# A change to a kernel

A Trainium2 kernel in raw Bass. Each change is traced through the code before it is run; then its result is given, and at the end why.

## The inputs

The reference program's inputs, by name, type and shape:

~~~text
x: float32 [2, 1024, 256]
cond_256: float32 [2, 64]
mask_SxS_bk1: bool [1024, 1024]
L0_cond_rms_w: float32 [256]
L0_cond_wg_W: float32 [256, 8]
L0_cond_wg_b: float32 [8]
L0_cond_gg_W: float32 [64, 8]
L0_cond_gg_b: float32 [8]
L0_cond_W1: float32 [8, 256, 512]
L0_cond_b1: float32 [8, 512]
L0_cond_W2: float32 [8, 512, 512]
L0_cond_b2: float32 [8, 512]
L0_cond_W3: float32 [8, 512, 256]
L0_cond_b3: float32 [8, 256]
L0_attn_Wqkv: float32 [256, 768]
L0_attn_bqkv: float32 [768]
L0_attn_Wg: float32 [256, 682]
L0_attn_bg: float32 [682]
L0_attn_Wu: float32 [256, 682]
L0_attn_bu: float32 [682]
L0_attn_Wd: float32 [682, 256]
L0_attn_bd: float32 [256]
L0_attn_g1: float32 [256]
L0_attn_b1: float32 [256]
L0_attn_g2: float32 [256]
L0_attn_b2: float32 [256]
L0_cond2_Wq: float32 [256, 256]
L0_cond2_Wk: float32 [256, 256]
L0_cond2_Wv: float32 [256, 256]
L0_cond2_Wo: float32 [256, 256]
L0_cond2_rms_scale: float32 [256]
L0_cond2_Wc: float32 [512, 64]
L0_cond2_bc: float32 [512]
L0_ffn_gate_w: float32 [16, 256]
L0_ffn_w_gate: float32 [16, 256, 128]
L0_ffn_w_up: float32 [16, 256, 128]
L0_ffn_w_down: float32 [16, 128, 256]
L0_ffn_sw_gate: float32 [256, 128]
L0_ffn_sw_up: float32 [256, 128]
L0_ffn_sw_down: float32 [128, 256]
~~~

## The kernel

This version passes the check below. Parts that the changes do not touch are left out, as marked.

~~~python
from contextlib import ExitStack
import concourse.bass as bass
from concourse import mybir
ALU = mybir.AluOpType
ACT = mybir.ActivationFunctionType
F32 = mybir.dt.float32
F32R = mybir.dt.float32r
BF16 = mybir.dt.bfloat16
I32 = mybir.dt.int32
U32 = mybir.dt.uint32
U8 = mybir.dt.uint8
AX = mybir.AxisListType
P = 128
GT = 512
ET = 256
PASSES = ((0, 0), (0, 1), (1, 0))
MASKED = -1e30
class Chain:
    def __init__(self, eng, sem):
        self.eng, self.sem, self.base, self.k = eng, sem, 0, 0
    def on(self, eng):
        self.eng = eng
        return self
    def link(self, ins):
        self.k += 1
        ins.then_inc(self.sem, 1)
        self.eng.wait_ge(self.sem, self.base + self.k)
def adaln_block(nc, d, out):
    T, D = d["x"].shape
    B = d["cond"].shape[0]
    S = T // B
    C = d["cond"].shape[1]
    NT, KC, G = T // P, D // P, T // GT
    TG = GT // P
    NB = NT // B
    E1, _, M1 = d["W1"].shape
    MC = M1 // P
    F = d["Wg"].shape[1]
    FC = -(-F // P)
    FR = F - (FC - 1) * P
    E2, _, H2 = d["w_gate"].shape
    HD = 16
    NH = D // HD
    HC = NH // KC
    VW = HD + 2
    LW = D + 2
    QT = S // P
    with ExitStack() as ctx:
        def sem(name):
            return ctx.enter_context(nc.semaphore(name))
        def sb(name, shape, dt=F32):
            return ctx.enter_context(nc.sbuf_tensor(name, shape, dt))
        psum = ctx.enter_context(nc.psum_tensor("psum", [P, 8, GT], F32))
# ... lines 54 to 59 left out
        TILES = 2 * T // ET + 2 * (E1 - 2) + 2
        LONG = (TILES + T // ET) * ET
        x_rows = nc.dram_tensor("x_rows", [LONG, D], F32, kind="Internal").ap()
        y_rows = nc.dram_tensor("y_rows", [LONG, D], F32, kind="Internal").ap()
# ... lines 64 to 75 left out
                def _(pe):
                    for u in range(KC * G):
                        k, g = u % KC, u // KC
                        if u >= 4:
                            pe.wait_ge(lo_done, n0 + u - 3)
                        for j in range(TG):
                            t = pe.transpose(ps[u % 4][:, j * P:(j + 1) * P],
                                             src[:, g * TG + j, k * P:(k + 1) * P], ident[:, :])
                        t.then_inc(turned, 1)
                @block.scalar
                def _(act):
                    for u in range(KC * G):
                        k, g = u % KC, u // KC
                        act.wait_ge(turned, n0 + u + 1)
                        act.activation(act_hi[:, k, g * GT:(g + 1) * GT], ps[u % 4][:, :],
                                       ACT.Copy).then_inc(hi_done, 1)
                @block.vector
                def _(dve):
                    for u in range(KC * G):
                        k, g = u % KC, u // KC
                        sl = slice(g * GT, (g + 1) * GT)
                        dve.wait_ge(hi_done, n0 + u + 1)
                        dve.tensor_tensor(act_lo[:, k, sl], ps[u % 4][:, :], act_hi[:, k, sl],
                                          ALU.subtract).then_inc(lo_done, 1)
        def norm_rows(chain, act_req, act_ack, n_done, var_ap, tmp, eps, scale=1.0):
            chain.link(chain.eng.tensor_scalar(tmp, var_ap, scale, eps, ALU.mult, ALU.add))
            chain.eng.tensor_copy(tmp, tmp).then_inc(act_req, 1)
            chain.eng.wait_ge(act_ack, n_done)
            chain.link(chain.eng.reciprocal(tmp, tmp))
        def stage_gate1():
            loaded, tok_in, w_in = [sem(f"g1_xT{g}") for g in range(G)], sem("g1_x"), sem("g1_w")
# ... lines 107 to 112 left out
            with ExitStack() as st:
                def sbl(name, shape, dt=F32):
                    return st.enter_context(nc.sbuf_tensor(name, shape, dt))
# ... lines 116 to 141 left out
                def _(sp):
# ... lines 143 to 151 left out
                    sp.wait_ge(idn, 8)
                    rows = x_rows[0:TILES * ET, :].rearrange("(p n) d -> p n d", p=P)
                    part = TILES * ET // P // 4
                    for n in range(4):
                        sp.dma_start(rows[:, n * part:(n + 1) * part, :],
                                     zero[:, :].unsqueeze(1).to_broadcast([P, part, D])).then_inc(filled, 16)
                @block.gpsimd
                def _(pool):
# ... lines 160 to 179 left out
                    for i in range(NT):
                        for n in range(2):
                            pool.indirect_dma_start(
                                out=x_rows, out_offset=bass.IndirectOffsetOnAxis(ap=place[:, i, n:n + 1], axis=0),
                                in_=xk[:, i, :], in_offset=None).then_inc(scattered, 16)
                    pool.wait_ge(scattered, 16 * 2 * NT)
                @block.scalar
                def _(act):
                    act.dma_start(xk[:, :, :], x_tok).then_inc(tok_in, 16)
                    act.wait_ge(tok_in, 16)
                    for i in range(NT):
                        if i:
                            act.wait_ge(sq, i)
                        act.activation(junk[:, :], xk[:, i, :], ACT.Square,
                                       accum_out=ss[:, i:i + 1]).then_inc(sq, 1)
                    act.wait_ge(root_in, 1)
                    act.activation(r[:, :], r[:, :], ACT.Sqrt).then_inc(root, 1)
                    act.wait_ge(ein, 1)
                    act.activation(w8[:, :, :], z[:, :, :], ACT.Exp).then_inc(eout, 1)
# ... lines 199 to 220 left out
                    ch.link(dve.tensor_tensor(z[:, :, :], ps[0][:, 0:NT * E1].rearrange("p (i e) -> p i e", i=NT),
                                              r[:, :].unsqueeze(2).to_broadcast([P, NT, E1]), ALU.mult))
                    for b in range(B):
                        ch.link(dve.tensor_tensor(z[:, b * NB:(b + 1) * NB, :], z[:, b * NB:(b + 1) * NB, :],
                                                  bb[:, b, :].unsqueeze(1).to_broadcast([P, NB, E1]), ALU.add))
                    ch.link(dve.tensor_reduce(mx[:, :], z[:, :, :], AX.X, ALU.max))
                    dve.tensor_tensor(z[:, :, :], z[:, :, :], mx[:, :].unsqueeze(2).to_broadcast([P, NT, E1]),
                                      ALU.subtract).then_inc(ein, 1)
                    dve.wait_ge(eout, 1)
                    ch.link(dve.tensor_reduce(sm[:, :], w8[:, :, :], AX.X, ALU.add))
                    ch.link(dve.reciprocal(sm[:, :], sm[:, :]))
                    ch.link(dve.tensor_tensor(w8[:, :, :], w8[:, :, :],
                                              sm[:, :].unsqueeze(2).to_broadcast([P, NT, E1]), ALU.mult))
                    for i in range(NT):
                        last = dve.max(top[:, i, :], w8[:, i, :])
                    ch.link(last)
                    for i in range(NT):
                        last = dve.max_index(idx[:, i, :], top[:, i, :], w8[:, i, :])
                    ch.link(last)
                    ch.link(dve.tensor_copy(idf[:, :, :], idx[:, :, :]))
                    dve.wait_ge(idn, 3)
                    dve.wait_ge(idn, 10)
                    for n in range(2):
                        ch.link(dve.tensor_tensor(oh[n][:, :, :], io[:, :].unsqueeze(1).to_broadcast([P, NT, E1]),
                                                  idf[:, :, n:n + 1].to_broadcast([P, NT, E1]), ALU.is_equal))
                    ch.link(dve.tensor_tensor(sel[:, :, :], oh[0][:, :, :], oh[1][:, :, :], ALU.add))
                    dve.tensor_reduce(selsum[:, :], sel[:, :, :].rearrange("p i e -> p e i"), AX.X,
                                      ALU.add).then_inc(selected, 1)
                    dve.wait_ge(ranked, 1)
                    ch.link(dve.tensor_copy(cnt[:, :], ps[2][:, NT * E1:(NT + 1) * E1]))
                    ch.link(dve.tensor_tensor(cmp_[:, :, :], cnt[:, :].unsqueeze(2).to_broadcast([P, E1, T // ET]),
                                              thr[:, :].unsqueeze(1).to_broadcast([P, E1, T // ET]), ALU.is_gt))
                    ch.link(dve.tensor_reduce(nt[:, :], cmp_[:, :, :], AX.X, ALU.add))
                    ch.link(dve.tensor_scalar(nt[:, :], nt[:, :], 2.0, None, ALU.max))
                    ch.link(dve.tensor_tensor(tri8[:, :, :], tri8[:, :, :],
                                              nt[:, :].unsqueeze(1).to_broadcast([P, E1, E1]), ALU.mult))
                    ch.link(dve.tensor_reduce(bt[:, :], tri8[:, :, :], AX.X, ALU.add))
                    ch.link(dve.tensor_copy(tiles[:, 0, :], nt[:, :]))
                    ch.link(dve.tensor_copy(tiles[:, 1, :], bt[:, :]))
                    ch.link(dve.tensor_reduce(sm[:, 0:1], nt[:, :], AX.X, ALU.add))
                    ch.link(dve.tensor_scalar(tiles[:, 2, 0:1], sm[:, 0:1], -1.0, float(LONG // ET - 1),
                                              ALU.mult, ALU.add))
                    ch.link(dve.tensor_scalar(bt[:, :], bt[:, :], float(ET), float(ET), ALU.mult, ALU.add))
                    ch.link(dve.tensor_tensor(pos[:, :, :], ps[2][:, 0:NT * E1].rearrange("p (i e) -> p i e", i=NT),
                                              bt[:, :].unsqueeze(1).to_broadcast([P, NT, E1]), ALU.add))
                    for n in range(2):
                        ch.link(dve.tensor_tensor(oh[n][:, :, :], oh[n][:, :, :], pos[:, :, :], ALU.mult))
                        ch.link(dve.tensor_reduce(pf[:, :, n], oh[n][:, :, :], AX.X, ALU.add))
                    dve.tensor_copy(place[:, :, :], pf[:, :, :]).then_inc(placed, 1)
                @block.tensor
                def _(pe):
                    pe.wait_ge(wready, 2)
                    for b in range(B):
                        last = pe.matmul(ps[1][:, b * E1:(b + 1) * E1], cTb[:, b, :], gg[:, :], start=True, stop=True)
                    last.then_inc(cbias, 1)
                    w2 = (wgh, wgl)
                    for i in range(NT):
                        if i % TG == 0:
                            pe.wait_ge(asplit, i // TG + 1)
                        for n, (k, (a, b)) in enumerate((k, p) for k in range(KC) for p in PASSES):
                            last = pe.matmul(ps[0][:, i * E1:(i + 1) * E1], actT[a][:, k, i * P:(i + 1) * P],
                                             w2[b][:, k, :], start=n == 0, stop=n == 3 * KC - 1)
                    last.then_inc(logit, 1)
                    pe.wait_ge(selected, 1)
                    pe.matmul(ps[2][:, 0:NT * E1], tri[:, :], sel[:, :, :].rearrange("p i e -> p (i e)"),
                              start=True, stop=False)
                    for k in range(1, NT):
                        pe.matmul(ps[2][:, k * E1:NT * E1], ones[:, :],
                                  sel[:, 0:NT - k, :].rearrange("p i e -> p (i e)"), start=False, stop=k == NT - 1)
                    pe.matmul(ps[2][:, NT * E1:(NT + 1) * E1], ones[:, :], selsum[:, :],
                              start=False, stop=True, skip_group_check=True).then_inc(ranked, 1)
        def stage_experts1():
            win, wsp = [sem(f"e1_win{n}") for n in range(3)], sem("e1_wsplit")
            wch = sem("e1_dve")
            xin, xturned, xhi, xsp = sem("e1_xin"), sem("e1_xturned"), sem("e1_xhi"), sem("e1_xsplit")
            h_ps, evac, h_hi, h_s = sem("e1_hps"), sem("e1_evac"), sem("e1_hhi"), sem("e1_hsplit")
            o_ps, o_add, stored, zeroed = sem("e1_ops"), sem("e1_oadd"), sem("e1_stored"), sem("e1_zeroed")
            unused = sem("e1_unused")
            O2, O3 = KC * M1, KC * M1 + MC * M1
            NW = O3 + MC * D
            PARTS = ((0, O2, KC), (O2, O3, MC), (O3, NW, MC))
            CH = 2 * MC
            CP = CH // 2
            TT = ET // P
            assert TT * D == GT and 2 * ET == GT and KC * ET == GT
            with ExitStack() as st:
                def sbl(name, shape, dt=F32):
                    return st.enter_context(nc.sbuf_tensor(name, shape, dt))
                raw = sbl("e1_raw", [P, NW])
                w = [[sbl(f"e1_w{p}{h}", [P, NW], F32R) for h in "hl"] for p in range(2)]
                h1 = [sbl(f"e1_h1{h}", [P, MC, ET], F32R) for h in "hl"]
                h2 = [sbl(f"e1_h2{h}", [P, MC, ET], F32R) for h in "hl"]
                u = sbl("e1_u", [P, CP, 2, ET])
                xg, xs = sbl("e1_xg", [P, TT, D]), [sbl(f"e1_xs{h}", [P, KC, ET], F32R) for h in "hl"]
                yo, nobody = sbl("e1_yo", [P, TT, D]), sbl("e1_nobody", [P, TT, D])
                rawb, bias = sbl("e1_rawb", [P, 2, MC]), sbl("e1_bias", [P, 2, 2, MC])
                rawb3, bias3 = sbl("e1_rawb3", [P, D]), sbl("e1_bias3", [P, 2, D])
                block = st.enter_context(nc.Block())
                def experts(eng, between, step):
                    def turn(t, last):
                        for par in range(2):
                            e = bass.ds(2 * t + par, 1)
                            count = eng.value_load(tiles[0:1, 0, e], min_val=2, max_val=T // ET)
                            first = eng.value_load(tiles[0:1, 1, e], min_val=0, max_val=TILES - 3)
                            step(first, par, 1 - par, (t, par, last))
                            between(t, par, last)
                            with eng.Fori(1, count) as i:
                                step(first + i, par, par, None)
                    with eng.Fori(0, E1 // 2 - 1) as t:
                        turn(t, False)
                    turn(E1 // 2 - 1, True)
                    count = eng.value_load(tiles[0:1, 0, E1 - 1:E1], min_val=2, max_val=T // ET)
                    first = eng.value_load(tiles[0:1, 1, E1 - 1:E1], min_val=0, max_val=TILES - 3)
                    return first + count
                rows = lambda v, n: v.rearrange("(n j p) d -> p n j d", p=P, j=TT)[:, bass.ds(n, 1), :, :]
                tile4 = lambda v: v[:, :, :].unsqueeze(1)
                @block.sync
                def _(sp):
                    def load_weights(e):
                        for n, (name, (o, o_end, c)) in enumerate(zip(("W1", "W2", "W3"), PARTS)):
                            src = d[name].rearrange("e (c p) n -> p e c n", p=P)[:, bass.ds(e, 1), :, :]
                            sp.dma_start(raw[:, o:o_end].rearrange("p (a c n) -> p a c n", a=1, c=c),
                                         src).then_inc(win[n], 16)
                            if n == 0:
                                for m in range(2):
                                    sp.dma_start(rawb[:, m:m + 1, :],
                                                 d[f"b{m + 1}_cols"][:, bass.ds(e, 1), :]).then_inc(win[n], 16)
                            if n == 2:
                                sp.dma_start(rawb3[:, :], d["b3"].rearrange("e d -> (e d)")[bass.ds(e * D, D)]
                                             .partition_broadcast(P)).then_inc(win[n], 16)
                    def load_rows(n):
                        sp.dma_start(tile4(xg), rows(x_rows, n)).then_inc(xin, 16)
                    def store_rows(n):
                        sp.wait_ge(o_add, n + 2)
                        sp.dma_start(rows(y_rows, n), tile4(yo)).then_inc(stored, 16)
                    def step(n, par, par3, _):
                        sp.wait_ge(xturned, n + 1)
                        load_rows(n + 2)
                        store_rows(n)
                    def between(t, par, last):
                        if last:
                            return
                        e = 2 * t + par
                        sp.wait_ge(wsp, 3 * (e + 2))
                        load_weights(e + 2)
                    load_weights(0)
                    load_rows(1)
                    sp.wait_ge(wsp, 3)
                    load_weights(1)
                    n = experts(sp, between, step)
                    store_rows(n)
                @block.tensor
                def _(pe):
                    def turn_rows(n):
                        pe.wait_ge(xin, (n + 1) * 16)
                        for k in range(KC):
                            for j in range(TT):
                                last = pe.transpose(ps[5][:, k * ET + j * P:k * ET + (j + 1) * P],
                                                    xg[:, j, k * P:(k + 1) * P], ident[:, :])
                        last.then_inc(xturned, 1)
                    def hidden(wt, o, kc, src, n, half):
                        for m in range(MC):
                            c = half * MC + m
                            if m % 2 == 0:
                                pe.wait_ge(evac, n * CH + c + 2)
                            bank = ps[c // 2][:, (c % 2) * ET:(c % 2 + 1) * ET]
                            for k in range(kc):
                                if half and m == 0 and k % 2 == 0:
                                    pe.wait_ge(h_s, (n + 1) * CP + k // 2 + 1)
                                for i, (a, b) in enumerate(PASSES):
                                    last = pe.matmul(bank, wt[a][:, o + k * M1 + m * P:o + k * M1 + (m + 1) * P],
                                                     src[b][:, k, :], start=k + i == 0, stop=k == kc - 1 and i == 2)
                            last.then_inc(h_ps, 1)
                    def layer3(wt, n):
                        pe.wait_ge(h_s, (n + 1) * CP)
                        pe.wait_ge(o_add, n + 1)
                        for j in range(TT):
                            for i, (k, (a, b)) in enumerate((k, p) for k in range(MC) for p in PASSES):
                                last = pe.matmul(ps[4][:, j * D:(j + 1) * D], h2[a][:, k, j * P:(j + 1) * P],
                                                 wt[b][:, O3 + k * D:O3 + (k + 1) * D],
                                                 start=i == 0, stop=i == 3 * MC - 1)
                        last.then_inc(o_ps, 1)
                    def step(n, par, par3, at):
                        if at is not None:
                            pe.wait_ge(wsp, (2 * at[0] + at[1] + 1) * 3)
                        pe.wait_ge(xsp, n + 1)
                        hidden(w[par], 0, KC, xs, n, 0)
                        layer3(w[par3], n)
                        turn_rows(n + 1)
                        hidden(w[par], O2, MC, h1, n, 1)
                    turn_rows(0)
                    pe.wait_ge(zeroed, 5)
                    n = experts(pe, lambda *_: None, step)
                    layer3(w[1], n)
                @block.scalar
                def _(act):
                    act.nop().then_inc(evac, CH)
                    def rows_hi(n):
                        act.wait_ge(xturned, n + 1)
                        act.activation(xs[0][:, :, :], ps[5][:, :].rearrange("p (k t) -> p k t", k=KC),
                                       ACT.Copy).then_inc(xhi, 1)
                    def step(n, par, par3, at):
                        if at is not None:
                            act.wait_ge(wsp, (2 * at[0] + at[1] + 1) * 3)
                        for c in range(CH):
                            if c == MC:
                                rows_hi(n + 1)
                            if c % 2 == 0:
                                act.wait_ge(h_ps, n * CH + c + 2)
                                act.wait_ge(h_s, n * CP + c // 2 + 1)
                            act.activation(u[:, c // 2, c % 2, :], ps[c // 2][:, (c % 2) * ET:(c % 2 + 1) * ET],
                                           ACT.Relu, bias=bias[:, par, c // MC, c % MC:c % MC + 1]).then_inc(evac, 1)
                    rows_hi(0)
                    experts(act, lambda *_: None, step)
                @block.gpsimd
                def _(pool):
                    for v in (h2[0][:, :, :], h2[1][:, :, :], w[1][0][:, O3:NW], w[1][1][:, O3:NW]):
                        pool.memset(v.bitcast(F32), 0.0).then_inc(zeroed, 1)
                    pool.memset(bias3[:, 1, :], 0.0).then_inc(zeroed, 1)
                    pool.nop().then_inc(h_s, CP)
                    pool.memset(nobody[:, :, :], 0.0).then_inc(zeroed, 1)
                    pool.wait_ge(zeroed, 6)
                    count = pool.value_load(tiles[0:1, 0, E1 - 1:E1], min_val=2, max_val=T // ET)
                    first = pool.value_load(tiles[0:1, 1, E1 - 1:E1], min_val=0, max_val=TILES - 3)
                    with pool.Fori(first + count + 1, LONG // ET) as n:
                        pool.dma_start(rows(y_rows, n), tile4(nobody)).then_inc(unused, 16)
                    def step(n, par, par3, _):
                        for c in range(CP):
                            h = (h1, h2)[c // (CP // 2)]
                            k = 2 * (c % (CP // 2))
                            pool.wait_ge(h_hi, n * CP + c + 1)
                            pool.tensor_tensor(h[1][:, k:k + 2, :], u[:, c, :, :], h[0][:, k:k + 2, :],
                                               ALU.subtract).then_inc(h_s, 1)
                    n = experts(pool, lambda *_: None, step)
                    left = pool.value_load(tiles[0:1, 2, 0:1], min_val=1, max_val=LONG // ET)
                    pool.wait_ge(unused, left * 16)
                    pool.wait_ge(stored, n * 16 + 32)
                @block.vector
                def _(dve):
                    ch = Chain(dve, wch)
                    dve.nop().then_inc(o_add, 1)
                    dve.nop().then_inc(stored, 16)
                    def split_weights(par, e, n):
                        o, o_end, _ = PARTS[n]
                        dve.wait_ge(win[n], (e + 1) * (48, 16, 32)[n])
                        if n == 0:
                            ch.link(dve.tensor_copy(bias[:, par, :, :], rawb[:, :, :]))
                        if n == 2:
                            ch.link(dve.tensor_copy(bias3[:, par, :], rawb3[:, :]))
                        ch.link(dve.tensor_copy(w[par][0][:, o:o_end], raw[:, o:o_end]))
                        dve.tensor_tensor(w[par][1][:, o:o_end], raw[:, o:o_end], w[par][0][:, o:o_end],
                                          ALU.subtract).then_inc(wsp, 1)
                    def rows_lo(n):
                        dve.wait_ge(xhi, n + 1)
                        dve.tensor_tensor(xs[1][:, :, :], ps[5][:, :].rearrange("p (k t) -> p k t", k=KC),
                                          xs[0][:, :, :], ALU.subtract).then_inc(xsp, 1)
                    def hi(n, c):
                        h = (h1, h2)[c // (CP // 2)]
                        k = 2 * (c % (CP // 2))
                        dve.wait_ge(evac, (n + 1) * CH + 2 * c + 2)
                        dve.tensor_copy(h[0][:, k:k + 2, :], u[:, c, :, :]).then_inc(h_hi, 1)
                    def output(n, par3):
                        dve.wait_ge(o_ps, n + 1)
                        dve.wait_ge(stored, (n + 1) * 16)
                        dve.tensor_tensor(yo[:, :, :], ps[4][:, :].rearrange("p (j d) -> p j d", j=TT),
                                          bias3[:, par3, :].unsqueeze(1).to_broadcast([P, TT, D]),
                                          ALU.add).then_inc(o_add, 1)
                    def step(n, par, par3, at):
                        def next_weights(part):
                            if at is not None and not (at[2] and at[1]):
                                if part == 0:
                                    ch.base, ch.k = before + (2 * at[0] + at[1]) * 5, 0
                                split_weights(1 - par, 2 * at[0] + at[1] + 1, part)
                        for c in range(CP // 2):
                            hi(n, c)
                        next_weights(0)
                        output(n, par3)
                        rows_lo(n + 1)
                        next_weights(1)
                        for c in range(CP // 2, CP):
                            hi(n, c)
                        next_weights(2)
                    for n in range(3):
                        split_weights(0, 0, n)
                    before = ch.k
                    rows_lo(0)
                    dve.wait_ge(zeroed, 5)
                    n = experts(dve, lambda *_: None, step)
                    output(n, 1)
        def stage_combine():
            gathered, added = [sem(f"co_in{g}") for g in range(G)], sem("co_add")
            with ExitStack() as st:
                two = st.enter_context(nc.sbuf_tensor("co_two", [P, NT, 2, D], F32))
                block = st.enter_context(nc.Block())
                @block.gpsimd
                def _(pool):
                    for i in range(NT):
                        for n in range(2):
                            pool.indirect_dma_start(
                                out=two[:, i, n, :], out_offset=None, in_=y_rows,
                                in_offset=bass.IndirectOffsetOnAxis(ap=place[:, i, n:n + 1], axis=0))\
                                .then_inc(gathered[i // TG], 16)
                @block.vector
                def _(dve):
                    for g in range(G):
                        dve.wait_ge(gathered[g], 16 * 2 * TG)
                        for i in range(g * TG, (g + 1) * TG):
                            dve.tensor_scalar(y[:, i, :], two[:, i, 0, :], top2[:, i, 0:1], None,
                                              ALU.mult).then_inc(added, 1)
                        dve.wait_ge(added, (g + 1) * TG)
                        for i in range(g * TG, (g + 1) * TG):
                            dve.scalar_tensor_tensor(out=y[:, i, :], in0=two[:, i, 1, :], scalar=top2[:, i, 1:2],
                                                     in1=y[:, i, :], op0=ALU.mult, op1=ALU.add)
        def weights_split(dve, ch, pairs, done):
            for raw, hi, lo in pairs:
                ch.link(dve.tensor_copy(hi, raw))
                dve.tensor_tensor(lo, raw, hi, ALU.subtract).then_inc(done, 1)
        def stage_linear_attention():
            kvh = [ctx.enter_context(nc.sbuf_tensor(f"la_kv{h}", [P, B, KC, LW], F32R)) for h in "hl"]
            w_in, wsp = sem("la_win"), sem("la_wsplit")
            qps, qu, qm, qe = sem("la_qps"), sem("la_qu"), sem("la_qm"), sem("la_qe")
            kps, kt, ke, ks = sem("la_kps"), sem("la_kt"), sem("la_ke"), sem("la_ks")
            kvps, kvs, ones = sem("la_kvps"), sem("la_kvs"), sem("la_ones")
            with ExitStack() as st:
                def sbl(name, shape, dt=F32):
                    return st.enter_context(nc.sbuf_tensor(name, shape, dt))
                raw = sbl("la_raw", [P, KC, 3 * D])
# ... lines 548 to 553 left out
                NQ = KC * G
                @block.sync
                def _(sp):
                    sp.dma_start(raw[:, :, :], d["Wqkv"].rearrange("(k p) n -> p k n", p=P)).then_inc(w_in, 16)
                    sp.dma_start(bq[:, :], d["bq_cols"]).then_inc(w_in, 16)
                    sp.dma_start(bkv[:, :], d["bqkv"][D:3 * D].partition_broadcast(P)).then_inc(w_in, 16)
# ... lines 560 to 570 left out
                    def project(i):
                        if i >= 2:
                            pe.wait_ge(kt, i - 1)
                        for n, (k, (a, b)) in enumerate((k, p) for k in range(KC) for p in PASSES):
                            last = pe.matmul(ps[2 + i % 2][:, :], actT[a][:, k, i * P:(i + 1) * P],
                                             w[b][:, k, D:3 * D], start=n == 0, stop=n == 3 * KC - 1)
                        last.then_inc(kps, 1)
# ... lines 578 to 606 left out
                def _(pool):
                    for p_ in range(2):
                        pool.memset(kt_s[p_][0][:, 2 * D:2 * D + 2].bitcast(F32), 0.0).then_inc(ones, 1)
                        pool.memset(kt_s[p_][1][:, 2 * D:2 * D + 2].bitcast(F32), 0.0).then_inc(ones, 1)
                    pool.wait_ge(ones, 4)
                    for p_ in range(2):
                        pool.memset(kt_s[p_][0][:, 2 * D:2 * D + 1].bitcast(F32), 1.0).then_inc(ones, 1)
# ... lines 614 to 668 left out
        def stage_linear_out(kvh):
            nps, nuse = sem("lo_ps"), sem("lo_used")
            req, ack, gin = sem("lo_req"), sem("lo_ack"), sem("lo_gin")
            with ExitStack() as st:
                def sbl(name, shape, dt=F32):
                    return st.enter_context(nc.sbuf_tensor(name, shape, dt))
# ... lines 675 to 679 left out
                def _(sp):
                    for n, name in enumerate(("g1", "be1")):
                        sp.dma_start(gb[:, n, :], d[name].partition_broadcast(P)).then_inc(gin, 16)
                @block.tensor
                def _(pe):
                    for i in range(NT):
                        if i >= 4:
                            pe.wait_ge(nuse, i - 3)
                        for n, (c, (a, b)) in enumerate((c, p) for c in range(KC) for p in PASSES):
                            last = pe.matmul(ps[i % 4][:, 0:LW], qp[a][:, c, i * P:(i + 1) * P],
                                             kvh[b][:, i // NB, c, :], start=n == 0, stop=n == 3 * KC - 1)
                        last.then_inc(nps, 1)
                @block.scalar
                def _(act):
                    act.wait_ge(req, 1)
                    act.activation(rstd[:, :], rstd[:, :], ACT.Sqrt).then_inc(ack, 1)
                @block.vector
                def _(dve):
                    ch = dve_chain.on(dve)
                    for i in range(NT):
                        dve.wait_ge(nps, i + 1)
                        ch.link(dve.tensor_scalar(den[:, i:i + 1], ps[i % 4][:, D:D + 1], 1e-6, None, ALU.add))
                        ch.link(dve.reciprocal(den[:, i:i + 1], den[:, i:i + 1]))
                        dve.scalar_tensor_tensor(out=y[:, i, :], in0=ps[i % 4][:, 0:D], scalar=den[:, i:i + 1],
                                                 in1=y[:, i, :], op0=ALU.mult, op1=ALU.add).then_inc(nuse, 1)
                    dve.wait_ge(nuse, NT)
                    dve.wait_ge(gin, 32)
                    layer_norm(ch, dve, (req, ack), y, stats, mv, rstd, gb, 1)
        def stage_feed_forward():
# ... lines 709 to 713 left out
            with ExitStack() as st:
                def sbl(name, shape, dt=F32):
                    return st.enter_context(nc.sbuf_tensor(name, shape, dt))
# ... lines 717 to 745 left out
                    def up(s):
                        g, m = s // FC, s % FC
                        for v, (wt, bank) in enumerate(((wg, ps[s % 2]), (wu, ps[2 + s % 2]))):
                            if s == 0:
                                pe.wait_ge(wsp, v + 1)
                            if s >= 2:
                                pe.wait_ge((sil, h32d)[v], s - 1)
                            for n, (k, (a, b)) in enumerate((k, p) for k in range(KC) for p in PASSES):
                                last = pe.matmul(bank[:, :], wt[a][:, k, m * P:(m + 1) * P],
                                                 actT[b][:, k, g * GT:(g + 1) * GT], start=n == 0,
                                                 stop=n == 3 * KC - 1)
                            last.then_inc(hps, 1)
                    def down(g):
                        if g == 0:
                            pe.wait_ge(wsp, 4)
                        pe.wait_ge(hsp, (g + 1) * FC)
                        for j in range(TG):
                            i = g * TG + j
                            if i >= 4:
                                pe.wait_ge(used, i - 3)
                            for n, (m, (a, b)) in enumerate((m, p) for m in range(FC) for p in PASSES):
                                last = pe.matmul(ps[4 + j][:, 0:D], hh[a][:, m, j * P:(j + 1) * P],
                                                 wd[b][:, m, :], start=n == 0, stop=n == 3 * FC - 1)
                            last.then_inc(ops, 1)
# ... lines 770 to 777 left out
                def _(act):
                    act.wait_ge(gin, 16 * 7)
                    for s in range(G * FC):
                        m = s % FC
                        act.wait_ge(hps, 2 * s + 1)
                        if s >= 2:
                            act.wait_ge(h32d, s - 1)
                        act.activation(sl_sb[:, s % 2, :], ps[s % 2][:, :], ACT.Silu,
                                       bias=bg[:, m:m + 1]).then_inc(sil, 1)
                    act.wait_ge(req, 1)
                    act.activation(rstd[:, :], rstd[:, :], ACT.Sqrt).then_inc(ack, 1)
                @block.gpsimd
                def _(pool):
                    pool.memset(bg[:, FC - 1:FC], 0.0).then_inc(padded, 1)
                    pool.memset(bu[:, FC - 1:FC], 0.0).then_inc(padded, 1)
                    for s in range(G * FC):
                        m = s % FC
                        pool.wait_ge(hhi, s + 1)
                        pool.tensor_tensor(hh[1][:, m, :], h32[:, s % 2, :], hh[0][:, m, :],
                                           ALU.subtract).then_inc(hsp, 1)
# ... lines 798 to 830 left out
                    def add(g):
                        for j in range(TG):
                            i = g * TG + j
                            dve.wait_ge(ops, i + 1)
                            dve.tensor_tensor(y[:, i, :], ps[4 + j][:, 0:D], y[:, i, :], ALU.add).then_inc(used, 1)
# ... lines 836 to 841 left out
        def stage_residual():
            xin, radd = [sem(f"re_x{g}") for g in range(G)], sem("re_add")
            with ExitStack() as st:
                xk = st.enter_context(nc.sbuf_tensor("re_xtok", [P, NT, D], F32))
                block = st.enter_context(nc.Block())
                @block.sync
                def _(sp):
                    for g in range(G):
                        sp.dma_start(xk[:, g * TG:(g + 1) * TG, :], x_tok[:, g * TG:(g + 1) * TG, :]).then_inc(xin[g], 16)
                @block.vector
                def _(dve):
                    for g in range(G):
                        sl = slice(g * TG, (g + 1) * TG)
                        dve.wait_ge(xin[g], 16)
                        dve.tensor_tensor(y[:, sl, :], y[:, sl, :], xk[:, sl, :], ALU.add).then_inc(radd, 1)
        def stage_project(kT, v_tok, n_live, live_at, mbias, pen, onesb, identb):
# ... lines 858 to 860 left out
            with ExitStack() as st:
                def sbl(name, shape, dt=F32):
                    return st.enter_context(nc.sbuf_tensor(name, shape, dt))
# ... lines 864 to 874 left out
                def _(sp):
                    for n, name in enumerate(("WqT", "WkT", "WvT")):
                        sp.dma_start(raw[:, n, :, :], d[name].rearrange("(k p) n -> p k n", p=P)).then_inc(w_in, 16)
                    sp.dma_start(m32[:, :, :], d["mask"].rearrange("(q p) t -> p q t", p=P)).then_inc(m_in, 16)
                @block.gpsimd
                def _(pool):
                    pool.memset(one[:, :], 1.0).then_inc(cset, 1)
                    pool.iota(rank[:, :], pattern=[[1, QT]], base=0, channel_multiplier=0,
                              allow_small_or_imprecise_dtypes=True).then_inc(cset, 1)
# ... lines 884 to 910 left out
                def _(act):
                    for u in range(2 * KC * G):
                        m, g = u // G % KC, u % G
                        dst = (qp, kT)[u // (KC * G)][0]
                        act.wait_ge(qps, u + 1)
                        act.activation(dst[:, m, g * GT:(g + 1) * GT], ps[u % 4][:, :], ACT.Copy).then_inc(qhi, 1)
                    for i in range(NT):
                        act.wait_ge(vps, i + 1)
                        act.activation(v_tok[:, i, :], ps[4 + i % 3][:, 0:D], ACT.Copy).then_inc(vev, 1)
# ... lines 920 to 956 left out
        def stage_attention(kT, v_tok, n_live, live_at, mbias, pen, identb):
# ... lines 958 to 961 left out
            with ExitStack() as st:
                def sbl(name, shape, dt=F32):
                    return st.enter_context(nc.sbuf_tensor(name, shape, dt))
# ... lines 965 to 970 left out
                NP = HC * P
# ... lines 972 to 978 left out
                NSTEP = QT * KC
                NS = B * NSTEP
                HB = GT // P
                SCALE = float(HD) ** -0.5
# ... lines 983 to 985 left out
                hs = lambda c: slice(c * HC, (c + 1) * HC)
                def key_tile(eng, part, b, c, jt):
                    return eng.tensor_tensor(
                        kb[part][:, b, c, :, :],
                        kT[part][:, c, bass.ds(b * S + jt * P, P)].unsqueeze(1).to_broadcast([P, HC, P]),
                        hm[:, :].unsqueeze(2).to_broadcast([P, HC, P]), ALU.mult)
# ... lines 992 to 1014 left out
                    def turn_over(j, s):
                        step = j * NS + s
                        pe.wait_ge(pex, step + 1)
                        pe.wait_ge(ptev, step + 1)
                        for h in range(HC):
                            last = pe.transpose(ptb[:, h, :], pn[:, s % 2, h * P:(h + 1) * P], ident[:, :])
                        last.then_inc(ptps, 1)
                    def values(j, s):
                        b, u, c = at(s)
                        step = j * NS + s
                        pe.wait_ge(ptev, step + 2)
                        pe.wait_ge(added, step + NS - 1)
                        for h in range(HC):
                            last = pe.matmul(ps[6 + s % 2][:, h * (HD + 1):(h + 1) * (HD + 1)],
                                             pT[:, s % 2, h, :], vb[:, b, c * HC + h, :],
                                             start=True, stop=True)
                        last.then_inc(pvps, 1)
# ... lines 1032 to 1045 left out
                    def exponentials(j, s):
                        step = j * NS + s
                        act.wait_ge(moved, step + NS + 1)
                        act.wait_ge(sub, step + 3)
                        act.activation(pn[:, s % 2, :], pn[:, s % 2, :], ACT.Exp, scale=SCALE).then_inc(pex, 1)
# ... lines 1051 to 1073 left out
                    def scale(j, s):
                        b, u, c = at(s)
                        step = j * NS + s
                        pool.wait_ge(pex, step + 1)
                        pool.wait_ge(added, step + 1)
                        pool.tensor_tensor(acc[:, b, u, hs(c), :], acc[:, b, u, hs(c), :],
                                           pn[:, s % 2, NP:NP + HC].unsqueeze(2).to_broadcast([P, HC, HD + 1]),
                                           ALU.mult).then_inc(scaled, 1)
                    def factor(j, s):
                        b, u, c = at(s)
                        step = j * NS + s
                        pool.wait_ge(mnew, step + 1)
                        pool.wait_ge(scaled, step + 1)
                        pool.wait_ge(moved, step + 1)
                        pool.tensor_tensor(pn[:, s % 2, NP:NP + HC], mx[:, b, u, hs(c)], mn[:, s % 2, :],
                                           ALU.subtract).then_inc(diff, 1)
                        pool.wait_ge(diff, step + 1)
                        pool.tensor_copy(mx[:, b, u, hs(c)], mn[:, s % 2, :]).then_inc(moved, 1)
# ... lines 1092 to 1107 left out
                def _(dve):
# ... lines 1109 to 1112 left out
                    LAG = 4
                    def add(j, s):
                        b, u, c = at(s)
                        step = j * NS + s
                        dve.wait_ge(scaled, step + 3)
                        dve.wait_ge(pvps, step + 1)
                        dve.tensor_tensor(acc[:, b, u, hs(c), :],
                                          ps[6 + s % 2][:, 0:HC * (HD + 1)].rearrange("p (h e) -> p h e", e=HD + 1),
                                          acc[:, b, u, hs(c), :], ALU.add).then_inc(added, 1)
# ... lines 1122 to 1159 left out
        def stage_condition(xc, comb, E2):
            names = ("win", "wsp", "cin", "sil", "csb", "mod", "ops", "used", "sq", "req", "ack")
            w_in, wsp, cin, sil, csb, modp, ops, used, sq, req, ack = (sem(f"cd_{x}") for x in names)
            with ExitStack() as st:
                def sbl(name, shape, dt=F32):
                    return st.enter_context(nc.sbuf_tensor(name, shape, dt))
# ... lines 1166 to 1175 left out
                def _(sp):
                    sp.dma_start(raw[:, :, :], d["WoT"].rearrange("(k p) n -> p k n", p=P)).then_inc(w_in, 16)
                    sp.dma_start(wc[:, :], d["WcT"]).then_inc(cin, 16)
                    sp.dma_start(cT[:, :], d["condT"]).then_inc(cin, 16)
                    sp.dma_start(bc[:, :], d["bc"].partition_broadcast(P)).then_inc(cin, 16)
                    sp.dma_start(rs[:, :], d["rms_scale"].partition_broadcast(P)).then_inc(cin, 16)
                @block.tensor
                def _(pe):
                    pe.wait_ge(csb, 1)
                    for b in range(B):
                        pe.matmul(ps[4 + b][:, :], cb[:, b, :], wc[:, :], start=True, stop=True).then_inc(modp, 1)
                    pe.wait_ge(wsp, 1)
                    for i in range(NT):
                        if i >= 4:
                            pe.wait_ge(used, i - 3)
                        for n, (k, (a, b)) in enumerate((k, p) for k in range(KC) for p in PASSES):
                            last = pe.matmul(ps[i % 4][:, 0:D], actT[a][:, k, i * P:(i + 1) * P],
                                             w[b][:, k, :], start=n == 0, stop=n == 3 * KC - 1)
                        last.then_inc(ops, 1)
                @block.scalar
                def _(act):
                    act.wait_ge(cin, 64)
                    act.activation(cT[:, :], cT[:, :], ACT.Silu).then_inc(sil, 1)
                    for i in range(NT):
                        act.wait_ge(used, i + 1)
                        if i:
                            act.wait_ge(sq, i)
                        act.activation(junk[:, :], xc[:, i, :], ACT.Square, accum_out=ss[:, i:i + 1]).then_inc(sq, 1)
                    act.wait_ge(req, 1)
                    act.activation(r[:, :], r[:, :], ACT.Sqrt).then_inc(ack, 1)
# ... lines 1206 to 1230 left out
        def stage_gate2(xc, comb):
            names = ("gin", "sq", "gate_rows", "gps", "gsp", "lps", "ein", "eout", "isq", "iroot")
            gin, sq, r1, gps, gsp, lps, ein, eout, isq, iroot = (sem(f"g2_{x}") for x in names)
            with ExitStack() as st:
                def sbl(name, shape, dt=F32):
                    return st.enter_context(nc.sbuf_tensor(name, shape, dt))
# ... lines 1237 to 1244 left out
                def _(sp):
                    sp.dma_start(gw[:, :], d["gate_w"]).then_inc(gin, 16)
# ... lines 1247 to 1261 left out
                def _(pe):
                    pe.wait_ge(r1, 1)
                    for k in range(KC):
                        last = pe.transpose(ps[0][:, k * E2:(k + 1) * E2], gw[:, k * P:(k + 1) * P], ident[0:E2, 0:E2])
                    last.then_inc(gps, 1)
                    pe.wait_ge(gsp, 1)
                    for i in range(NT):
                        for n, (k, (a, b)) in enumerate((k, p) for k in range(KC) for p in PASSES):
                            last = pe.matmul(ps[1][:, i * E2:(i + 1) * E2], actT[a][:, k, i * P:(i + 1) * P],
                                             gT[b][:, k, :], start=n == 0, stop=n == 3 * KC - 1)
                    last.then_inc(lps, 1)
# ... lines 1273 to 1304 left out
        def stage_experts2(comb):
# ... lines 1306 to 1308 left out
            LAG = 2
            NE = E2 + 1
            NW = 2 * KC * H2 + D
            OU, OD = KC * H2, 2 * KC * H2
            SP_ = 2 * G
            HS = 4
            with ExitStack() as st:
                def sbl(name, shape, dt=F32):
                    return st.enter_context(nc.sbuf_tensor(name, shape, dt))
# ... lines 1318 to 1324 left out
                    def load(e, slot):
                        for name, o, c, n in (("w_gate", 0, KC, H2), ("w_up", OU, KC, H2), ("w_down", OD, 1, D)):
                            src = d[name].rearrange("e (c p) n -> p e c n", p=P)[:, bass.ds(e, 1), :, :]
                            sp.dma_start(raw[:, slot, o:o + c * n].rearrange("p (a c n) -> p a c n", a=1, c=c),
                                         src).then_inc(win[slot], 16)
# ... lines 1330 to 1345 left out
                def _(pe):
                    def up(s, step, e):
                        par, g = (s // G) % 2, s % G
                        if g == 0:
                            pe.wait_ge(wsp, e + 1)
                        for v, (o, bank) in enumerate(((0, ps[s % 2]), (OU, ps[2 + s % 2]))):
                            pe.wait_ge((sil, h32d)[v], step + 1)
                            for n, (k, (a, b)) in enumerate((k, p) for k in range(KC) for p in PASSES):
                                last = pe.matmul(bank[:, :], w[par][a][:, o + k * H2:o + (k + 1) * H2],
                                                 actT[b][:, k, g * GT:(g + 1) * GT], start=n == 0,
                                                 stop=n == 3 * KC - 1)
                            last.then_inc(hps, 1)
                    def down(s, step):
                        par = (s // G) % 2
                        pe.wait_ge(hsp, step + 1)
                        for j in range(TG):
                            pe.wait_ge(used, step * TG + j + 1)
                            for n, (a, b) in enumerate(PASSES):
                                last = pe.matmul(ps[4 + j][:, 0:D], hh[a][:, s % HS, j * P:(j + 1) * P],
                                                 w[par][b][:, OD:OD + D], start=n == 0, stop=n == 2)
                            last.then_inc(ops, 1)
# ... lines 1367 to 1372 left out
                    for s in range(G):
                        if s + LAG < G:
                            up(s + LAG, E2 * G + s + LAG, E2)
                        down(s, E2 * G + s)
                def hidden_steps(eng, body):
                    for s in range(LAG):
                        body(s, s, None, 0, False)
                    with eng.Fori(0, E2 // 2 - 1) as t:
                        for s in range(SP_):
                            body(s + LAG, t * SP_ + s + LAG, s, t, False)
                    for s in range(SP_):
                        body(s + LAG, (E2 // 2 - 1) * SP_ + s + LAG, s, E2 // 2 - 1, True)
                    for s in range(G):
                        body(s + LAG if s + LAG < G else None, E2 * G + s + LAG, s, E2 // 2, True)
                @block.scalar
                def _(act):
                    act.nop().then_inc(sil, 2)
                    def body(s, step, *_):
                        if s is None:
                            return
                        act.wait_ge(hps, 2 * step + 1)
                        act.wait_ge(h32d, step + 1)
                        act.activation(sl_sb[:, s % 2, :], ps[s % 2][:, :], ACT.Silu).then_inc(sil, 1)
                    hidden_steps(act, body)
                @block.gpsimd
                def _(pool):
                    def body(s, step, *_):
                        if s is None:
                            return
                        pool.wait_ge(hhi, step + 1)
                        pool.tensor_tensor(hh[1][:, s % HS, :], h32[:, s % 2, :], hh[0][:, s % HS, :],
                                           ALU.subtract).then_inc(hsp, 1)
                    hidden_steps(pool, body)
# ... lines 1406 to 1409 left out
                    def split(par, loads, ch):
                        dve.wait_ge(win[par], 48 * loads)
                        ch.link(dve.tensor_copy(w[par][0][:, :], raw[:, par, :]))
                        dve.tensor_tensor(w[par][1][:, :], raw[:, par, :], w[par][0][:, :], ALU.subtract).then_inc(wsp, 1)
# ... lines 1414 to 1454 left out
        with ExitStack() as st:
            def sbm(name, shape, dt=F32):
                return st.enter_context(nc.sbuf_tensor(name, shape, dt))
# ... lines 1458 to 1469 left out
def kernel(**inputs):
# ... lines 1471 to 1495 left out
    def cols(v):
        return v[:v.size // P * P].reshape(-1, P).T
# ... lines 1498 to 1501 left out
    d = {k[3:]: nc.dram_tensor(k, v.shape, mb.dt.from_np(v.dtype), kind="ExternalInput").ap()
         for k, v in arrays.items()}
    out = nc.dram_tensor("out", d["x"].shape, mb.dt.float32, kind="ExternalOutput").ap()
# ... lines 1505 to 1508 left out
~~~

## The check

Each version is built for the chip and then run in the instruction-level simulator with its race detector on. The run must end, and the outputs must be finite and agree with the reference within bounds. A version can fail by a data race, a semaphore race, a deadlock, NaN or inf, wrong values, a read of memory that it has not written, or a refusal by the build. The simulator fills memory that was never written with NaN and refuses most reads of bytes that still belong to an earlier tile.

## Change 1, to the kernel above

~~~diff
--- before.py
+++ after.py
@@ -332,6 +332,8 @@
                     count = eng.value_load(tiles[0:1, 0, E1 - 1:E1], min_val=2, max_val=T // ET)
                     first = eng.value_load(tiles[0:1, 1, E1 - 1:E1], min_val=0, max_val=TILES - 3)
                     return first + count
+                def load_rows(eng, n):
+                    eng.dma_start(tile4(xg), rows(x_rows, n)).then_inc(xin, 16)
                 rows = lambda v, n: v.rearrange("(n j p) d -> p n j d", p=P, j=TT)[:, bass.ds(n, 1), :, :]
                 tile4 = lambda v: v[:, :, :].unsqueeze(1)
                 @block.sync
@@ -348,14 +350,10 @@
                             if n == 2:
                                 sp.dma_start(rawb3[:, :], d["b3"].rearrange("e d -> (e d)")[bass.ds(e * D, D)]
                                              .partition_broadcast(P)).then_inc(win[n], 16)
-                    def load_rows(n):
-                        sp.dma_start(tile4(xg), rows(x_rows, n)).then_inc(xin, 16)
                     def store_rows(n):
                         sp.wait_ge(o_add, n + 2)
                         sp.dma_start(rows(y_rows, n), tile4(yo)).then_inc(stored, 16)
                     def step(n, par, par3, _):
-                        sp.wait_ge(xturned, n + 1)
-                        load_rows(n + 2)
                         store_rows(n)
                     def between(t, par, last):
                         if last:
@@ -364,7 +362,6 @@
                         sp.wait_ge(wsp, 3 * (e + 2))
                         load_weights(e + 2)
                     load_weights(0)
-                    load_rows(1)
                     sp.wait_ge(wsp, 3)
                     load_weights(1)
                     n = experts(sp, between, step)
@@ -425,11 +422,13 @@
                         for c in range(CH):
                             if c == MC:
                                 rows_hi(n + 1)
+                                load_rows(act, n + 2)
                             if c % 2 == 0:
                                 act.wait_ge(h_ps, n * CH + c + 2)
                                 act.wait_ge(h_s, n * CP + c // 2 + 1)
                             act.activation(u[:, c // 2, c % 2, :], ps[c // 2][:, (c % 2) * ET:(c % 2 + 1) * ET],
                                            ACT.Relu, bias=bias[:, par, c // MC, c % MC:c % MC + 1]).then_inc(evac, 1)
+                    load_rows(act, 1)
                     rows_hi(0)
                     experts(act, lambda *_: None, step)
                 @block.gpsimd
~~~

### Trace

1. The hunks, in order.
 - Hunk 1 adds a shared `load_rows(eng, n)` beside `experts`. It issues `eng.dma_start(tile4(xg), rows(x_rows, n))` and adds 16 to `xin`.
 - Hunk 2 deletes the `load_rows` of SP, and from SP's `step` the wait `sp.wait_ge(xturned, n + 1)` and the call `load_rows(n + 2)`.
 - Hunk 3 deletes `load_rows(1)` from SP's prologue.
 - Hunk 4 calls `load_rows(act, n + 2)` in ScalarE's `step`, after `rows_hi(n + 1)` at `c == MC`, and `load_rows(act, 1)` before `rows_hi(0)`.
 - Touched: the single buffer `xg`, DRAM `x_rows`, semaphores `xin` and `xturned`. No tile shape or bank changes.

2. Names and legality. `load_rows` refers to `tile4` and `rows`, which are assigned on the two lines after it. Both exist before any block body calls it, so the lookup succeeds. The Trainium skill's DMA page states that DMAs issued from ACT are HWDGE, as from SP. The copy is F32 to F32, with no cast, transpose or accumulate, so moving it to ACT is legal. The index `n + 2` is built from `first`, which `experts(act, ...)` loads on ACT itself.

3. Who writes `x_rows` before the first load? `stage_gate1` scatters to it, and `pool.wait_ge(scattered, 16 * 2 * NT)` stands in that stage's block. The new first load sits in the later block of `stage_experts1`, the same block that held SP's. The move opens no new question about the source bytes.

4. Overwriting `xg`. Formerly `sp.wait_ge(xturned, n + 1)` held tile n+2's load until `turn_rows(n)` had read `xg`. Now the guard is the wait inside `rows_hi(n + 1)`: `act.wait_ge(xturned, n + 2)`. That is one count higher than the deleted wait. Reads of `xg` are therefore covered, but does the higher count remain reachable?

5. Prologue by hand. ACT: `load_rows(act, 1)` gives `xin` = 16 on landing. PE: `turn_rows(0)` waits for `xin >= 16`, transposes into `ps[5]`, and `xturned` becomes 1. ACT: `rows_hi(0)` waits for `xturned >= 1`, passes, and `xhi` = 1. VectorE: `rows_lo(0)` gives `xsp` = 1. All of this progresses.

6. First step, n = 0, on PE. `pe.wait_ge(xsp, 1)` passes, and `hidden(..., 0)` fills the first-layer banks with `evac` already at CH from the `nop`. `layer3` waits for `h_s >= CP`, met by the Pool `nop` and later increments, and `o_add >= 1`, met by the VectorE `nop`. Then `turn_rows(1)` waits for `xin >= 32`.

7. First step, n = 0, on ACT. For c below MC it evacuates the first layer into `u`. At `c == MC` it calls `rows_hi(1)`, whose `act.wait_ge(xturned, 2)` comes before `load_rows(act, 2)`.

8. Who can lift `xin` from 16 to 32? The only increment of `xin` is inside `load_rows`; the only calls left are `load_rows(act, 1)`, already spent, and `load_rows(act, n + 2)`, which sits behind ACT's wait. Who can lift `xturned` from 1 to 2? Only `last.then_inc(xturned, 1)` at the end of `turn_rows(1)`, behind PE's wait on `xin`. PE waits for ACT's load and ACT waits for PE's turn. The cycle closes in the first step.

9. Could another engine break it? SP's new `step(n)` only stores: `sp.wait_ge(o_add, n + 2)`, then the `yo` DMA. VectorE at n = 0 runs the first `hi` calls, `output`, then `rows_lo(1)`, which waits for `xhi >= 2`, itself produced by the blocked `rows_hi(1)`. Pool then waits for `h_hi` of the second layer. None of them touches `xin` or `xturned`.

10. In the old order the count was satisfiable: SP waited for `xturned >= 1`, which `turn_rows(0)` gave, then loaded tile 2 and raised `xin` to 32 before `turn_rows(1)` needed it. The new position corresponds to a load two turns ahead, yet only one load is primed. The loop never reaches a middle or last trip.

11. The other places are sound or unreached: the source, the operands, and the guard on `xg`. No unordered access arises before the block, since ACT's load precedes PE's read through `xin` = 16. The cycle needs no particular schedule or routing, as `value_load(..., min_val=2, ...)` and the outer step run n = 0 in every case. The forecast is a deadlock between PE's `xin >= 32` and ACT's `xturned >= 2`.

Verdict before the run: it deadlocks (chance of passing: 2 in 100).

### Result

The version deadlocked.

~~~text
DeadlockException: Deadlock detected!
simulate(): machine quiescent with 16 timeline(s) still parked — deadlock:
  Core 0: PE waits for ACT, ACT waits for PE.
  The program has branches, so an instruction said to be still to come may never run.
  Core 0: PE is stuck at I-913 (Matmult, kernel.py:375): e1_xin (Sem130) is 16 and must be >= 32. ACT I-2134 (DMACopy, kernel.py:336) would add 16, but comes 2 instructions after I-2129, where ACT is stuck; 7 more instructions would add to it.
  Core 0: ACT is stuck at I-2129 (Activation, kernel.py:417): e1_xturned (Sem131) is 1 and must be >= 2. PE I-916 (Matmult, kernel.py:375) would add 1, but comes 3 instructions after I-913
~~~

## Trying a fix

Step 8 of the trace found this. PE's line, `e1_xin` 16 against 32, is `turn_rows(1)` waiting for `load_rows(act, 2)`. ACT's line, `e1_xturned` 1 against 2, is `rows_hi(1)` ahead of that load. The load must come first, behind `xturned >= n + 1`.

~~~diff
--- before.py
+++ after.py
@@ -422,6 +422,7 @@
                         for c in range(CH):
                             if c == MC:
+                                act.wait_ge(xturned, n + 1)
+                                load_rows(act, n + 2)
                                 rows_hi(n + 1)
-                                load_rows(act, n + 2)
                             if c % 2 == 0:
                                 act.wait_ge(h_ps, n * CH + c + 2)
~~~

`turn_rows(n)` has already raised `xturned` to `n + 1`, so ACT can load before `rows_hi(n + 1)` and PE gets `xin` of `(n + 2) * 16`. The restored wait orders the write of `xg`, and the increment of `xin`, after PE's earlier reads and wait. The first-half evacuations need only the first layer, so no new cycle appears. The remaining risk is a build limit on ACT's loop registers or its indexed DMA, which looks small. Chance of passing: 91 in 100.

The patched version passed the check.

The run confirms that with `load_rows(act, n + 2)` ahead of `rows_hi(n + 1)` the check passes; the patched version was not run on a chip. The patch cures the fault. Its added wait repeats what `rows_hi(n)` already waited for. "need only the first layer" is false: `act.wait_ge(h_s, n * CP + c // 2 + 1)` also needs Pool's earlier increments. The start of ScalarE's `step` is another possible place.

## Why change 1 failed

An engine cannot reach an instruction behind its own unmet wait, so a load must not follow a wait whose count is reached only after that same load's data has been consumed. A wait for an earlier turn, such as `xturned >= n + 1` ahead of load n+2, is allowed. The rule comes from the code and the message. Before the change the load stood in SP's stream, apart from ScalarE's waits.

A chip would likely hang too (not run): the Trainium skill's page on debugging hangs lists an unsatisfiable set of semaphore waits as a cause of hangs.

The trace in hindsight. The forecast of a deadlock was right. Step 8 decided it, with the counts from steps 5 to 7. Step 6 is loose in "and later increments": at n = 0 the Pool `nop` alone brings `h_s` to CP, which is all that `layer3` waits for on `h_s`.

Step 10 is false in "corresponds to a load two turns ahead": `turn_rows(n + 1)` is the very turn that consumes load n+2, so the failing position comes too late for that turn. The patched version still primes one load and passes.

Step 11 rests partly on a guess: `min_val=2` bounds the count, not `first`, and the lines that fill `tri8` are left out. The message's values fit n = 0, which settles that doubt for this run only, not for every case.

To carry over. When a load moves to another engine's stream, list the waits now in front of it there and check that none needs, through a consumer, the data this load brings.
